# A change to a kernel

A Trainium2 kernel in Tile. Each change is traced through the code before it is run; then its result is given, and at the end why.

## The inputs

From the reference program:

~~~python
kernel_name = 'mk_cond_resid_d1_seqx_r4_1c5ae6'
~~~

The reference program's inputs, by name, type and shape:

~~~text
x: float32 [128, 64, 256]
cond_1024: float32 [128, 256]
L0_cond_w_q: float32 [256, 256]
L0_cond_b_q: float32 [256]
L0_cond_w_k: float32 [256, 256]
L0_cond_b_k: float32 [256]
L0_cond_w_v: float32 [256, 256]
L0_cond_b_v: float32 [256]
L0_cond_w_o: float32 [256, 256]
L0_cond_b_o: float32 [256]
L0_cond_w_f1: float32 [256, 1024]
L0_cond_b_f1: float32 [1024]
L0_cond_w_f2: float32 [1024, 256]
L0_cond_b_f2: float32 [256]
L0_cond_w_ada: float32 [256, 1536]
L0_cond_b_ada: float32 [1536]
~~~

## The kernel

This version passes the check below.

~~~python
import heapq
import math
from contextlib import ExitStack
import concourse.bass as bass
import concourse.tile as tile
from concourse import mybir
from concourse.masks import make_identity
from concourse._compat import with_exitstack
F32 = mybir.dt.float32
AF = mybir.ActivationFunctionType
ALU = mybir.AluOpType
AX = mybir.AxisListType
MAXT = 0.9999899864196777
A = math.atanh(MAXT)
EPS = 1e-7
EPS2 = EPS * EPS
LN_EPS = 1e-6
SCL = 2.0**-16
RSCL = 2.0**-8
SMALL = 0.25
TANH_M = 7.90531110763549805**2
TANH_A = [
    -2.76076847742355e-16, 2.00018790482477e-13, -8.60467152213735e-11, 5.12229709037114e-08,
    1.48572235717979e-05, 6.37261928875436e-04, 4.89352455891786e-03,
]
TANH_B = [1.19825839466702e-06, 1.18534705686654e-04, 2.26843463243900e-03, 4.89352518554385e-03]
def _beta(a, b):
    return math.exp(math.lgamma(a) + math.lgamma(b) - math.lgamma(a + b))
class Buf:
    def __init__(self, ap, tag, bufs, space):
        self.ap, self.tag, self.bufs, self.space = ap, tag, bufs, space
        self.psum = space == "psum"
        self.log = []
        self.users = 0
        self.seq = None
class Op:
    __slots__ = ("ways", "eng", "fn", "occ", "key", "deps", "bufs", "n", "start", "end", "nbytes")
class Plan:
    def __init__(self, nc, tc):
        self.nc, self.tc = nc, tc
        self.ops, self.byname, self.tags = [], {}, {}
        self.key = 0
        self.open = None
    def tile(self, pool, shape, tag, name, bufs, dtype=F32, space="sbuf"):
        ap = pool.tile(shape, dtype, tag=tag, name=name, bufs=bufs)
        b = Buf(ap, tag, bufs, space)
        self.byname[ap.tensor.name] = b
        t = self.tags.setdefault(tag, [])
        b.seq = len(t)
        t.append(b)
        return ap
    def region(self, ap):
        b = self.byname.get(ap.tensor.name)
        if b is None:
            return None
        dims = ap.ap
        step = dims[0][0]
        off = int(ap.offset)
        full = b.ap.ap[0][0]
        p0, lo = divmod(off, full)
        hi = lo + 1 + sum(s * (n - 1) for s, n in dims[1:])
        if b.psum:
            lo, hi = lo // 512 * 512, (hi + 511) // 512 * 512
        return b, p0, p0 + dims[0][1], lo, hi
    def add(self, ways, ins, outs, reserve=(), nbytes=0):
        if self.open is not None:
            (eng, fn, occ, lat, _), = ways
            assert eng == self.open[0]
            self.open[1].append(fn)
            self.open[2] += occ
            self.open[3].extend(ins)
            self.open[4].extend(outs)
            self.open[5] = lat
            return
        op = Op()
        op.ways, op.eng, op.key, op.nbytes = ways, ways[0][0], (self.key, len(self.ops)), nbytes
        op.deps, op.bufs, op.n, op.fn = set(), [], len(self.ops), None
        seen = set()
        for ap, write in [(a, False) for a in ins] + [(a, True) for a in outs]:
            r = self.region(ap)
            if r is None:
                continue
            b, p0, p1, lo, hi = r
            if b.tag in ("ja", "jd"):
                continue
            for q0, q1, l, h, w, o in b.log:
                if o is not op and p0 < q1 and q0 < p1 and lo < h and l < hi:
                    if write or w or (b.psum and (len(ways) > 1 or len(o.ways) > 1 or o.eng != op.eng)):
                        op.deps.add(o)
            b.log.append((p0, p1, lo, hi, write, op))
            if id(b) not in seen:
                seen.add(id(b))
                op.bufs.append(b)
        for ap in reserve:
            b = self.byname[ap.tensor.name]
            if id(b) not in seen:
                seen.add(id(b))
                op.bufs.append(b)
        for b in op.bufs:
            b.users += 1
        self.ops.append(op)
    def group(self, eng, reserve=()):
        plan = self
        class G:
            def __enter__(self):
                plan.open = [eng, [], 0.0, [], [], 0.0]
            def __exit__(self, *a):
                e, fns, occ, ins, outs, lat = plan.open
                plan.open = None
                plan.add([(e, lambda: [f() for f in fns], occ, lat, False)], ins, outs, reserve)
        return G()
    def run(self):
        ops = self.ops
        users = {}
        waits = {}
        left = {}
        for o in ops:
            waits[o] = len(o.deps)
            for d in o.deps:
                users.setdefault(d, []).append(o)
        live = {t: 0 for t in self.tags}
        nxt = {t: 0 for t in self.tags}
        started = set()
        for t in self.tags.values():
            for b in t:
                left[b] = b.users
        engines = ["PE", "DVE", "ACT", "POOL", "SP"]
        ready = {e: [] for e in engines}
        free = {e: 0.0 for e in engines}
        held_by = {"DVE": 0.0, "POOL": 0.0}
        events = []
        seq = 0
        def offer(o):
            for w in o.ways:
                heapq.heappush(ready[w[0]], (o.key, o.n, o, w))
        for o in ops:
            if not waits[o]:
                offer(o)
        now, done, dma = 0.0, 0, 0.0
        order = []
        def room(o):
            for b in o.bufs:
                if b in started:
                    continue
                if b.psum or b.tag[0] == "j":
                    if live[b.tag] + sum(1 for c in o.bufs if c.tag == b.tag and c not in started) > b.bufs:
                        return False
                elif nxt[b.tag] != b.seq or live[b.tag] >= b.bufs:
                    return False
            return True
        while done < len(ops):
            progress = False
            for e in engines:
                if free[e] > now + 1e-9:
                    continue
                held, pick = [], None
                h = ready[e]
                other = {"DVE": "POOL", "POOL": "DVE"}.get(e)
                while h:
                    it = heapq.heappop(h)
                    if it[2].fn is not None:
                        continue
                    if not room(it[2]):
                        held.append(it)
                        continue
                    if e == "DVE" and it[3][4] and held_by[other] > now + 0.05:
                        if pick is None:
                            pick = it
                        else:
                            held.append(it)
                        if len(held) < 12:
                            continue
                        break
                    if pick is not None:
                        held.append(pick)
                    pick = it
                    break
                for it in held:
                    heapq.heappush(h, it)
                if pick is None:
                    continue
                o, (o.eng, o.fn, o.occ, lat, lock) = pick[2], pick[3]
                for b in o.bufs:
                    if b not in started:
                        started.add(b)
                        live[b.tag] += 1
                        nxt[b.tag] = max(nxt[b.tag], b.seq + 1)
                o.start = now
                if lock:
                    o.start = max(now, held_by[other])
                    held_by[e] = o.start + o.occ
                free[e] = o.start + o.occ
                if o.nbytes:
                    dma = max(dma, now + 2.0) + o.nbytes / 280e3
                    o.end = dma + 1.0
                else:
                    o.end = free[e] + lat
                order.append(o)
                seq += 1
                heapq.heappush(events, (o.end, seq, 0, o))
                heapq.heappush(events, (free[e], seq, 1, None))
                progress = True
            if progress:
                continue
            if not events:
                stuck = [(o.key, o.eng, [(b.ap.tensor.name, b in started, live[b.tag]) for b in o.bufs]) for e in engines for _, _, o, _ in ready[e][:2]]
                held = {t: [b.ap.tensor.name for b in bs if b in started and left[b]] for t, bs in self.tags.items()}
                held = {t: h for t, h in held.items() if len(h) >= self.tags[t][0].bufs and len(self.tags[t]) > self.tags[t][0].bufs}
                raise RuntimeError(f"no order: {done} of {len(ops)}; {stuck} {held}")
            now = events[0][0]
            while events and events[0][0] <= now + 1e-9:
                _, _, kind, o = heapq.heappop(events)
                if kind:
                    continue
                done += 1
                for u in users.get(o, ()):
                    waits[u] -= 1
                    if not waits[u]:
                        offer(u)
                for b in o.bufs:
                    left[b] -= 1
                    if not left[b]:
                        live[b.tag] -= 1
        self.span = max(o.end for o in ops)
        self.order = order
        return order
    def issue(self):
        with self.tc.manual_schedule():
            for o in self.order:
                o.fn()
    @staticmethod
    def _n(ap):
        n = 1
        for s in ap.shape[1:]:
            n *= s
        return n
    def _ps(self, *aps):
        return any(self.byname[a.tensor.name].psum for a in aps if a.tensor.name in self.byname)
    def _dve(self, fn, n, rate, ins, lock, more=0.0):
        return ("DVE", fn, 0.068 + n / rate + more, 0.115, lock and not self._ps(*ins))
    def _pool(self, fn, occ):
        return ("POOL", fn, occ, 0.11, True)
    def _act_way(self, fn, n, more=0.0):
        return ("ACT", fn, 0.095 + n / 1240.0 + more, 0.13, False)
    def ts(self, out, in0, s1, s2=None, op0=ALU.mult, op1=None, eng="DVE"):
        n = self._n(out)
        ptr = [s for s in (s1, s2) if not isinstance(s, (int, float, type(None)))]
        kw = {} if op1 is None else {"op1": op1}
        ways = []
        for e in eng.split("/"):
            if e == "DVE":
                rate = 960.0 if self._ps(in0, out) else 1330.0
                fn = lambda: self.nc.vector.tensor_scalar(out, in0, s1, s2, op0, **kw)
                ways.append(self._dve(fn, n, rate, [in0, out], True, 0.025 * len(ptr) * (n > 64)))
            elif e == "POOL":
                if op1 is None:
                    fn = lambda: self.nc.gpsimd.tensor_scalar(out, in0, s1, 1.0, op0, ALU.mult)
                else:
                    fn = lambda: self.nc.gpsimd.tensor_scalar(out, in0, s1, s2, op0, op1)
                ways.append(self._pool(fn, 0.16 + n / 700.0))
            else:
                assert op0 == ALU.mult and op1 in (None, ALU.add)
                if op1 is None:
                    fn2 = lambda: self.nc.scalar.activation(out, in0, AF.Copy, scale=s1)
                else:
                    fn2 = lambda: self.nc.scalar.activation(out, in0, AF.Identity, scale=s1, bias=s2)
                ways.append(self._act_way(fn2, n, 0.05 * len(ptr)))
        self.add(ways, [in0] + ptr, [out])
    def tt(self, out, a, b, op, eng="DVE"):
        n = self._n(out)
        ways = []
        for e in eng.split("/"):
            if e == "DVE":
                fn = lambda: self.nc.vector.tensor_tensor(out, a, b, op)
                ways.append(self._dve(fn, n, 960.0, [a, b], True))
            else:
                fn2 = lambda: self.nc.gpsimd.tensor_tensor(out, a, b, op)
                ways.append(self._pool(fn2, 0.1 + n / 465.0))
        self.add(ways, [a, b], [out])
    def stt(self, out, a, s, b, op0, op1, accum=None):
        n = self._n(out)
        ptr = [] if isinstance(s, (int, float)) else [s]
        fn = lambda: self.nc.vector.scalar_tensor_tensor(
            out, a, s, b, op0, op1, **({} if accum is None else {"accum_out": accum})
        )
        more = 0.05 * len(ptr) * (n > 64) + (0.0 if accum is None else 0.07)
        self.add(
            [self._dve(fn, n, 960.0, [a, b], True, more)], [a, b] + ptr, [out] + ([] if accum is None else [accum])
        )
    def recip(self, out, a):
        n = self._n(out)
        self.add([self._dve(lambda: self.nc.vector.reciprocal(out, a), n, 150.0, [a], False)], [a], [out])
    def reduce(self, out, a):
        fn = lambda: self.nc.vector.tensor_reduce(out, a, AX.X, ALU.add)
        self.add([self._dve(fn, self._n(a), 960.0, [a], False)], [a], [out])
    def copy(self, out, a, eng="DVE"):
        n = self._n(out)
        ways = []
        for e in eng.split("/"):
            if e == "DVE":
                rate = 960.0 if self._ps(a) else 1330.0
                ways.append(self._dve(lambda: self.nc.vector.tensor_copy(out, a), n, rate, [a], True))
            else:
                ways.append(self._act_way(lambda: self.nc.scalar.activation(out, a, AF.Copy), n))
        self.add(ways, [a], [out])
    def bn(self, out, a):
        self.add([self._dve(lambda: self.nc.vector.bn_stats(out, a), self._n(a), 960.0, [a], False)], [a], [out])
    def act(self, out, a, func, scale=1.0, bias=None, accum=None):
        n = self._n(out)
        ptr = [s for s in (scale, bias) if s is not None and not isinstance(s, (int, float))]
        kw = {}
        if bias is not None:
            kw["bias"] = bias
        if accum is not None:
            kw["accum_out"] = accum
        fn = lambda: self.nc.scalar.activation(out, a, func, scale=scale, **kw)
        more = 0.04 * len(ptr) + (0.093 if accum is not None else 0.0)
        self.add([self._act_way(fn, n, more)], [a] + ptr, [out] + ([] if accum is None else [accum]))
    def mm(self, out, lhsT, rhs, start, stop):
        n, k = self._n(rhs), lhsT.shape[0]
        occ = 2 * max(n / 1200.0 + 0.002, 0.11) if k == 128 else 0.066 if k == 64 else 0.041
        fn = lambda: self.nc.tensor.matmul(out, lhsT=lhsT, rhs=rhs, start=start, stop=stop)
        self.add([("PE", fn, occ, 0.2, False)], [lhsT, rhs], [out])
    def tr(self, out, a, ident):
        self.add([("PE", lambda: self.nc.tensor.transpose(out, a, ident), 0.12, 0.2, False)], [a, ident], [out])
    def dma(self, out, in_, nbytes, after=None):
        fn = lambda: self.nc.sync.dma_start(out=out, in_=in_)
        self.add([("SP", fn, 0.5, 0.0, False)], [in_], [out], nbytes=nbytes)
        if after is not None:
            self.ops[-1].deps.add(after)
        return self.ops[-1]
@with_exitstack
def kernel_body(
    ctx: ExitStack,
    tc: tile.TileContext,
    x: bass.AP,
    cond: bass.AP,
    w_q: bass.AP,
    b_q: bass.AP,
    w_k: bass.AP,
    b_k: bass.AP,
    w_v: bass.AP,
    b_v: bass.AP,
    w_o: bass.AP,
    b_o: bass.AP,
    w_f1: bass.AP,
    b_f1: bass.AP,
    w_f2: bass.AP,
    b_f2: bass.AP,
    w_ada: bass.AP,
    b_ada: bass.AP,
    out: bass.AP,
):
    nc = tc.nc
    P = 128
    B, S, D = x.shape
    H = 16
    HD = D // H
    FF = w_f1.shape[1]
    NJ = FF // P
    NT = B * S // P
    G = 4
    NG = NT // G
    R = _beta(HD / 2, 0.5) / _beta(D / 2, 0.5)
    assert S == 64 and D == 256 and NT % G == 0 and G % 4 == 0
    assert math.sqrt(H) / R < 1.0
    const = ctx.enter_context(tc.tile_pool(name="const", bufs=1))
    wk = ctx.enter_context(tc.tile_pool(name="wk", bufs=2))
    sm = ctx.enter_context(tc.tile_pool(name="sm", bufs=2))
    dr = ctx.enter_context(tc.tile_pool(name="dr", bufs=1, space=bass.MemoryType.DRAM))
    ps = ctx.enter_context(tc.tile_pool(name="ps", bufs=4, space=bass.MemoryType.PSUM))
    pl = Plan(nc, tc)
    def T(shape, tag, name, bufs=2):
        return pl.tile(wk, shape, tag, name, bufs)
    def C(shape, name):
        return pl.tile(const, shape, name, name, 1)
    def small(shape, tag, bufs=2):
        return pl.tile(sm, shape, tag, tag, bufs)
    def bank(name):
        return pl.tile(ps, [P, 512], "bank", name, 4, space="psum")
    def dbl(name):
        return pl.tile(ps, [P, 1024], "dbl", name, 2, space="psum")
    nc.scalar.preload_act_table_set("natural_log_exp_and_others")
    ident = C([P, P], "ident")
    make_identity(nc, ident)
    ones = C([P, 1], "ones")
    nc.vector.memset(ones, 1.0)
    par = C([P, 2], "par")
    nc.vector.tensor_reduce(
        par, ident.rearrange("p (g e s) -> p e g s", e=2, s=HD), AX.XY, ALU.add
    )
    ves = [C([P, 2, H, HD + 1], f"ve{k}") for k in range(2)]
    for v in ves:
        nc.vector.memset(v, R)
    x_t = x.rearrange("(i a) s d -> (a s) i d", a=2)
    out_t = out.rearrange("(i a) s d -> (a s) i d", a=2)
    KB = 1024
    xs = {}
    def load_x(g):
        t = T([P, G, D], "x", f"x{g}", 2)
        for h in range(G // 4):
            i0 = g * G + 4 * h
            pl.dma(t[:, 4 * h : 4 * h + 4, :], x_t[:, i0 : i0 + 4, :], 512 * KB, wrote if g else None)
        xs[g] = t
    def rsqrt_core(o, ss, tag, room=0):
        shape = list(ss.shape)
        room = [P, max(shape[1], room)] if len(shape) == 2 else shape
        e = small(room, tag + "e", 2)[:, : shape[1]]
        pl.act(e, ss, AF.Ln)
        pl.act(e, e, AF.Exp, scale=-0.5)
        t = small(room, tag + "t", 2)[:, : shape[1]]
        pl.tt(t, e, ss, ALU.mult)
        pl.stt(t, t, -0.5, e, ALU.mult, ALU.mult)
        pl.stt(o, t, 1.5, e, ALU.add, ALU.mult)
    def rsqrt_scaled(ss, tag):
        shape = list(ss.shape)
        m = small(shape, tag + "m", 2)
        pl.ts(m, ss, EPS2, SCL, ALU.max, ALU.mult)
        o = small(shape, tag + "o", 2)
        rsqrt_core(o, m, tag)
        return o
    def clip_factor(o, ss, tag):
        r = rsqrt_scaled(ss, tag)
        pl.ts(o, r, A * RSCL, 1.0, ALU.mult, ALU.min)
    def norm_scalars(st, tag, n, s, o, vv, room=0):
        def sc(k, bufs=1):
            return small([P, max(n, room)], tag + k, bufs)[:, :n]
        sm_, df, sv = sc("sm"), sc("df"), sc("sv")
        pl.tt(sm_, st[:, :, 1], st[:, :, 4], ALU.add)
        pl.tt(df, st[:, :, 1], st[:, :, 4], ALU.subtract)
        pl.tt(sv, st[:, :, 2], st[:, :, 5], ALU.add)
        s2 = sc("s2")
        pl.tt(s2, sm_, sm_, ALU.mult)
        pl.tt(df, df, df, ALU.mult)
        pl.stt(sv, df, D / 4.0, sv, ALU.mult, ALU.add)
        pl.stt(vv, s2, D / 4.0, sv, ALU.mult, ALU.add)
        m, rn = sc("m"), sc("rn")
        pl.ts(m, vv, EPS2, SCL, ALU.max, ALU.mult)
        rsqrt_core(rn, m, tag + "rn", room)
        nn, l1, l2, c, mm_, z = sc("nn"), sc("l1"), sc("l2"), sc("c"), sc("mm"), sc("z")
        pl.stt(nn, m, RSCL / SCL, rn, ALU.mult, ALU.mult)
        pl.ts(mm_, m, 1.0 / SCL, SMALL * SMALL, ALU.mult, ALU.min)
        pl.ts(nn, nn, MAXT, None, ALU.min)
        pl.ts(z, mm_, 1.0 / 11, None, ALU.mult)
        pl.act(l1, nn, AF.Ln, scale=1.0, bias=ones)
        pl.act(l2, nn, AF.Ln, scale=-1.0, bias=ones)
        for k in range(4, 0, -1):
            pl.stt(z, z, 1.0 / (2 * k + 1), mm_, ALU.add, ALU.mult)
        pl.tt(l1, l1, l2, ALU.subtract)
        pl.stt(l1, l1, 0.5 * RSCL, rn, ALU.mult, ALU.mult)
        pl.stt(z, z, 1.0, l1, ALU.add, ALU.subtract)
        pl.stt(z, nn, SMALL, z, ALU.is_lt, ALU.mult)
        pl.tt(c, z, l1, ALU.add)
        q, rq = sc("q"), sc("rq")
        pl.tt(q, c, c, ALU.mult)
        pl.stt(q, q, 1.0 / D, sv, ALU.mult, ALU.mult)
        pl.ts(q, q, LN_EPS, None, ALU.add)
        rsqrt_core(rq, q, tag + "rq", room)
        pl.tt(s, c, rq, ALU.mult)
        pl.stt(o, sm_, -0.5, s, ALU.mult, ALU.mult)
    def mobius_scalars(x2, wp, xpd, tag):
        def sc(k, bufs=1):
            return small([P, G], tag + k, bufs)
        p2 = wp[:, 1, :]
        r = rsqrt_scaled(wp, tag + "r")
        f, m = sc("f"), sc("m")
        pl.ts(f, r[:, 0, :], A * RSCL, 1.0, ALU.mult, ALU.min)
        pl.tt(m, f, f, ALU.mult)
        pl.tt(m, m, p2, ALU.mult)
        pl.ts(m, m, TANH_M, None, ALU.min)
        a_, b_ = TANH_A, TANH_B
        k, d = sc("k"), sc("d")
        pl.stt(k, m, a_[1] / a_[0], m, ALU.add, ALU.mult)
        pl.stt(d, m, b_[1] / b_[0], m, ALU.add, ALU.mult)
        for c in a_[2:6]:
            pl.stt(k, k, c / a_[0], m, ALU.add, ALU.mult)
        pl.stt(d, d, b_[2] / b_[0], m, ALU.add, ALU.mult)
        pl.ts(d, d, b_[3] / b_[0], b_[0] / a_[0], ALU.add, ALU.mult)
        rd = sc("rd")
        pl.recip(rd, d)
        pl.stt(k, k, a_[6] / a_[0], rd, ALU.add, ALU.mult)
        pl.tt(k, k, f, ALU.mult)
        pl.stt(k, r[:, 1, :], RSCL, k, ALU.mult, ALU.min)
        y2, xy = sc("y2"), sc("xy")
        pl.tt(y2, k, k, ALU.mult)
        pl.tt(y2, y2, p2, ALU.mult)
        pl.tt(xy, k, xpd, ALU.mult)
        t1, den = sc("t1"), sc("den")
        pl.stt(t1, xy, 2.0, y2, ALU.mult, ALU.add)
        pl.tt(den, x2, y2, ALU.mult)
        pl.stt(den, xy, 2.0, den, ALU.mult, ALU.add)
        pl.ts(den, den, 1.0, EPS, ALU.add, ALU.max)
        rq = sc("rq")
        pl.recip(rq, den)
        a, b = sc("a", 2), sc("b", 2)
        pl.stt(a, t1, 1.0, rq, ALU.add, ALU.mult)
        pl.stt(b, x2, 1.0, k, ALU.subtract, ALU.mult)
        pl.stt(b, b, -1.0, rq, ALU.mult, ALU.mult)
        return a, b
    cond_sb = T([P, D], "z", "cond_sb", 2)
    pl.dma(cond_sb, cond, 128 * KB)
    wada = [T([P, 6 * D], "u", f"wada{c}", 2) for c in range(2)]
    for k in range(2):
        for c in range(2):
            cols = slice(0, 512) if k == 0 else slice(512, 6 * D)
            pl.dma(wada[c][:, cols], w_ada[c * P : (c + 1) * P, cols], (256 + 256 * k) * KB)
        if k == 0:
            load_x(0)
            bada = []
            for n in range(3):
                t = T([P, 512], "hT", f"bada{n}", NJ + 1)
                pl.dma(t, b_ada[n * 512 : (n + 1) * 512].partition_broadcast(P), 256 * KB)
                bada.append(t)
    wqkv = C([P, 2, 3 * D], "wqkv")
    bqkv = C([P, 3 * D], "bqkv")
    wo = C([P, 2, D], "wo")
    bo = C([P, D], "bo")
    w1 = C([P, 2, FF], "w1")
    b1 = C([P, NJ], "b1")
    w2 = C([P, NJ, D], "w2")
    b2 = C([P, D], "b2")
    condT = T([P, 2, B], "kT", "condT", 2)
    cps = bank("cps")
    with pl.group("PE"):
        for c in range(2):
            pl.tr(cps[:, c * B : (c + 1) * B], cond_sb[:, c * P : (c + 1) * P], ident)
    pl.copy(condT.rearrange("p c b -> p (c b)"), cps[:, : 2 * B])
    ada = T([P, 6 * D], "pt", "ada", 1)
    ada_d = pl.tile(dr, [B, 6 * D], "ada_d", "ada_d", 1)
    for n in range(3):
        aps = bank(f"aps{n}")
        with pl.group("PE"):
            for c in range(2):
                pl.mm(aps, condT[:, c, :], wada[c][:, n * 512 : (n + 1) * 512], c == 0, c == 1)
        for h in range(2):
            k = 2 * n + h
            part = slice(h * D, (h + 1) * D)
            one = 1.0 if k in (1, 4) else 0.0
            pl.stt(ada[:, k * D : (k + 1) * D], aps[:, part], one, bada[n][:, part], ALU.add, ALU.add)
        wrote = pl.dma(ada_d[:, n * 512 : (n + 1) * 512], ada[:, n * 512 : (n + 1) * 512], 256 * KB)
        if n == 0:
            first = wrote
            for k, (w, b) in enumerate(((w_q, b_q), (w_k, b_k), (w_v, b_v))):
                pl.dma(wqkv[:, :, k * D : (k + 1) * D], w.rearrange("(c p) f -> p c f", p=P), 256 * KB, first)
                pl.dma(bqkv[:, k * D : (k + 1) * D], b.partition_broadcast(P), 128 * KB, first)
    pl.dma(wo, w_o.rearrange("(c p) f -> p c f", p=P), 256 * KB, wrote)
    pl.dma(bo, b_o.partition_broadcast(P), 128 * KB, wrote)
    pl.dma(b1, b_f1.rearrange("(j p) -> p j", p=P), 4 * KB, wrote)
    pl.dma(b2, b_f2.partition_broadcast(P), 128 * KB, wrote)
    def load_w1():
        pl.dma(w1, w_f1.rearrange("(c p) f -> p c f", p=P), 1024 * KB, wrote)
    def load_w2():
        pl.dma(w2, w_f2.rearrange("(j p) f -> p j f", p=P), 1024 * KB, wrote)
    def rows(dst, i0, n, k0, nk):
        for a in range(2):
            src = bass.AP(
                ada_d.tensor, ada_d.offset + (2 * i0 + a) * 6 * D + k0 * D,
                [[0, S], [2 * 6 * D, n], [1, nk * D]],
            )
            pl.dma(dst[a * S : (a + 1) * S], src, S * n * nk * D * 4)
    def modulated(src, l0, i0, s, o, k0, tag):
        y = T([P, 4, D], "y" + tag[0], f"y{tag}", 1)
        nss = small([P, 4], "nss" + tag[0])
        for t in range(4):
            pl.ts(y[:, t, :], src[:, l0 + t, :], s[:, t : t + 1], o[:, t : t + 1], ALU.mult, ALU.add, eng="ACT/DVE")
        for h in range(2):
            hs_ = slice(2 * h, 2 * h + 2)
            md = T([P, 2, 2 * D], "md" + tag[0], f"md{tag}{h}", 2)
            rows(md, i0 + 2 * h, 2, k0, 2)
            pl.tt(y[:, hs_, :], y[:, hs_, :], md[:, :, D : 2 * D], ALU.mult)
            pl.tt(y[:, hs_, :], y[:, hs_, :], md[:, :, 0:D], ALU.add, eng="POOL")
        for t in range(4):
            j = T([P, D], "ja", f"jy{tag}{t}", 1)
            pl.act(j, y[:, t, :], AF.Square, accum=nss[:, t : t + 1])
        f = small([P, 4], "fy" + tag[0])
        clip_factor(f, nss, "cf" + tag[0])
        return y, f
    def transposed(y, tag):
        yT = T([P, 2, 512], "yT" + tag[0], f"yT{tag}", 2)
        tp = dbl(f"tp{tag}")
        with pl.group("PE", [yT]):
            for c in range(2):
                for t in range(4):
                    pl.tr(tp[:, c * 512 + t * P : c * 512 + (t + 1) * P], y[:, t, c * P : (c + 1) * P], ident)
        pl.act(yT.rearrange("p c s -> p (c s)"), tp, AF.Copy)
        return yT
    def gated(w, gt, p, x_row, w2c, p2c, xpc, tag):
        pl.tt(p, w, gt, ALU.mult)
        for t in range(2):
            j1 = T([P, D], "ja", f"j1{tag}{t}", 1)
            pl.act(j1, w[:, t, :], AF.Square, accum=w2c[:, t : t + 1])
            j2 = T([P, D], "ja", f"j2{tag}{t}", 1)
            pl.act(j2, p[:, t, :], AF.Square, accum=p2c[:, t : t + 1])
            j3 = T([P, D], "jd", f"j3{tag}{t}", 1)
            pl.stt(j3, x_row[:, t, :], 1.0, p[:, t, :], ALU.mult, ALU.mult, accum=xpc[:, t : t + 1])
    def attention_pair(l, i0, t0, yT, fy, x_g, x1, wp, xpd):
        tag = f"a{i0}"
        u = T([P, 2, 3 * D], "u", f"u{tag}", 2)
        for t in range(2):
            qk = dbl(f"qkv{tag}{t}")
            cols = slice((t0 + t) * P, (t0 + t + 1) * P)
            with pl.group("PE", [u]):
                for n0, n1_ in ((0, 512), (512, 768)):
                    for c in range(2):
                        pl.mm(qk[:, n0:n1_], yT[:, c, cols], wqkv[:, c, n0:n1_], c == 0, c == 1)
            pl.stt(u[:, t, :], qk[:, 0 : 3 * D], fy[:, t0 + t : t0 + t + 1], bqkv, ALU.mult, ALU.add)
        hs = small([P, 6, H + 1], "hs")
        for t in range(2):
            usq = T([P, 3, D], "usq", f"usq{tag}{t}", 1)
            pl.act(usq.rearrange("p a d -> p (a d)"), u[:, t, :], AF.Square)
            pl.reduce(hs[:, 3 * t : 3 * t + 3, 0:H], usq.rearrange("p a (h e) -> p a h e", e=HD))
        pl.reduce(hs[:, :, H : H + 1], hs[:, :, 0:H])
        r = rsqrt_scaled(hs.rearrange("p a h -> p (a h)"), "rh").rearrange("p (a h) -> p a h", h=H + 1)
        lim = small([P, 6, 1], "lim")
        pl.ts(lim, r[:, :, H : H + 1], R * A * RSCL, R, ALU.mult, ALU.min)
        g = small([P, 6, H], "g")
        pl.stt(g, r[:, :, 0:H], A * RSCL, lim.to_broadcast([P, 6, H]), ALU.mult, ALU.min)
        ve = ves[(i0 // 2) % 2]
        for t in range(2):
            uq = u[:, t, 0:512].rearrange("p (a e) -> p a e", e=HD)
            gq = g[:, 3 * t : 3 * t + 2, :].rearrange("p a h -> p (a h)")
            pl.tt(uq, uq, gq.unsqueeze(2).to_broadcast([P, 2 * H, HD]), ALU.mult, eng="POOL")
        for t in range(2):
            pl.tt(
                ve[:, t, :, 0:HD], u[:, t, 512:768].rearrange("p (h e) -> p h e", e=HD),
                g[:, 3 * t + 2, :].unsqueeze(2).to_broadcast([P, H, HD]), ALU.mult,
            )
        kT = T([P, 2, 2, P], "kT", f"kT{tag}", 2)
        qx = T([P, 2, 2, 2, P], "qx", f"qx{tag}", 1)
        tq = dbl(f"tq{tag}")
        tq5 = tq.rearrange("p (a t f s) -> p a t f s", a=2, t=2, f=2)
        with pl.group("PE", [kT, qx]):
            for a in range(2):
                for t in range(2):
                    for f in range(2):
                        c0 = a * 256 + f * P
                        pl.tr(tq5[:, a, t, f, :], u[:, t, c0 : c0 + P], ident)
        for e in range(2):
            pl.act(
                qx.rearrange("p t f e s -> p (t f) e s")[:, :, e, :],
                tq5[:, 0].rearrange("p t f s -> p (t f) s"), AF.Copy, scale=par[:, e : e + 1],
            )
        pl.copy(kT.rearrange("p t f s -> p (t f s)"), tq[:, 512:1024], eng="DVE/ACT")
        pt = T([P, 4, 2, 2, 2, S], "pt", f"pt{tag}", 1)
        sc = [dbl(f"sc{tag}{k}").rearrange("p (r t f n) -> p r t f n", r=2, t=2, f=2) for k in range(2)]
        with pl.group("PE", [pt]):
            for t in range(2):
                for f in range(2):
                    for b in range(2):
                        for rg in range(4):
                            rows_ = slice(32 * rg, 32 * rg + 32)
                            toks = slice(S * b, S * b + S)
                            pl.mm(sc[rg // 2][toks, rg % 2, t, f], kT[rows_, t, f, toks], qx[rows_, t, f, :, toks], True, True)
        for k in range(2):
            pl.act(
                pt[:, 2 * k : 2 * k + 2].rearrange("p r t f e s -> p (r t f e s)"),
                sc[k].rearrange("p r t f n -> p (r t f n)"), AF.Exp, scale=1.0 / math.sqrt(HD),
            )
        z = T([P, 2, 2, 8, HD], "z", f"z{tag}", 2)
        av = dbl(f"av{tag}")
        avh = av.rearrange("p (b x) -> p b x", b=2)[:, :, : 16 * (HD + 1)].rearrange("p b (t h e) -> p b t h e", t=2, h=8)
        with pl.group("PE", [z]):
            for t in range(2):
                for h in range(8):
                    rg, e = h // 2, h % 2
                    for f in range(2):
                        for b in range(2):
                            toks = slice(S * b, S * b + S)
                            f_ = f ^ b
                            pl.mm(
                                avh[S * f_ : S * f_ + S, b, t, h, :], pt[toks, rg, t, f_, e, :], ve[toks, t, 8 * f_ + h, :],
                                True, True,
                            )
        rd = small([P, 2, 2, 8, 1], "rd")
        for b in range(2):
            pl.recip(rd[:, b], avh[:, b, :, :, HD : HD + 1])
            pl.tt(z[:, :, b], avh[:, b, :, :, 0:HD], rd[:, b].to_broadcast([P, 2, 8, HD]), ALU.mult)
        zT = T([P, 2, 2, 2, S], "zT", f"zT{tag}", 1)
        tz = bank(f"tz{tag}").rearrange("p (x f s) -> p x f s", x=4, f=2)
        zf = z.rearrange("p t b h d -> p (t b) (h d)")
        with pl.group("PE", [zT]):
            for k in range(4):
                pl.tr(tz[:, k].rearrange("p f s -> p (f s)"), zf[:, k, :], ident)
        for f in range(2):
            pl.copy(zT[:, f].rearrange("p t b s -> p (t b) s"), tz[:, :, f, :], eng="ACT/DVE")
        zTf = zT.rearrange("p c t b s -> p c (t b s)")
        w = T([P, 2, D], "w", f"w{tag}", 2)
        gt = T([P, 2, D], "ga", f"ga{tag}", 2)
        rows(gt, i0, 2, 2, 1)
        wps = bank(f"wp{tag}")
        with pl.group("PE", [w]):
            for t in range(2):
                for c in range(2):
                    pl.mm(wps[:, t * D : (t + 1) * D], zTf[:, c, t * P : (t + 1) * P], wo[:, c, :], c == 0, c == 1)
        pl.tt(w, wps.rearrange("p (t d) -> p t d", t=2), bo.unsqueeze(1).to_broadcast([P, 2, D]), ALU.add)
        gated(
            w, gt, x1[:, l : l + 2, :], x_g[:, l : l + 2, :], wp[:, 0, l : l + 2], wp[:, 1, l : l + 2],
            xpd[:, l : l + 2], tag,
        )
    def attention(g):
        x_g = xs[g]
        s, o, x2 = (t[:, g * G : (g + 1) * G] for t in (s_all, o_all, x2_all))
        x1 = T([P, G, D], "x1", f"x1_{g}", 3)
        wp, xpd = small([P, 2, G], "wpa"), small([P, G], "xpa")
        for qd in range(G // 4):
            i0 = g * G + 4 * qd
            tag = f"a{i0}"
            y, fy = modulated(x_g, 4 * qd, i0, s[:, 4 * qd : 4 * qd + 4], o[:, 4 * qd : 4 * qd + 4], 0, tag)
            yT = transposed(y, tag)
            for pr in range(2):
                attention_pair(4 * qd + 2 * pr, i0 + 2 * pr, 2 * pr, yT, fy, x_g, x1, wp, xpd)
        a, b = mobius_scalars(x2, wp, xpd, "ma")
        for i in range(G):
            ax = T([P, D], "jx", f"ax{g}_{i}", 2)
            pl.ts(ax, x_g[:, i, :], a[:, i : i + 1], None, ALU.mult, eng="ACT/POOL")
            pl.stt(x1[:, i, :], x1[:, i, :], b[:, i : i + 1], ax, ALU.mult, ALU.add)
        return x1
    def mlp(g, x1):
        st = small([P, G, 6], "n2st")
        for i in range(G):
            pl.bn(st[:, i, :], x1[:, i, :])
        s, o, x2 = small([P, G], "n2s"), small([P, G], "n2o"), small([P, G], "n2vv", 3)
        norm_scalars(st, "n2", G, s, o, x2)
        p2 = T([P, G, D], "p2", f"p2_{g}", 2)
        wp, xpd = small([P, 2, G], "wpm"), small([P, G], "xpm")
        for qd in range(G // 4):
            l0 = 4 * qd
            i0 = g * G + l0
            tag = f"m{i0}"
            y, fy = modulated(x1, l0, i0, s[:, l0 : l0 + 4], o[:, l0 : l0 + 4], 3, tag)
            for t in range(4):
                pl.ts(y[:, t, :], y[:, t, :], fy[:, t : t + 1], None, ALU.mult, eng="ACT/DVE")
            yT = transposed(y, tag)
            hT = []
            hacc = [T([P, 512], "hacc", f"hacc{tag}{k}", 2) for k in range(2)]
            for j in range(NJ):
                hj = T([P, 512], "hT", f"hT{tag}{j}", NJ + 1)
                hp = bank(f"hp{tag}{j}")
                with pl.group("PE", [hj]):
                    for c in range(2):
                        pl.mm(hp, w1[:, c, j * P : (j + 1) * P], yT[:, c, :], c == 0, c == 1)
                pl.act(hj, hp, AF.Identity, bias=b1[:, j : j + 1])
                hT.append(hj)
                if j % (NJ // 2) == 0:
                    hq = T([P, NJ // 2, 512], "hq", f"hq{tag}{j}", 1)
                pl.act(hq[:, j % (NJ // 2), :], hj, AF.Square)
                if j % (NJ // 2) == NJ // 2 - 1:
                    pl.reduce(hacc[j // (NJ // 2)], hq.rearrange("p j s -> p s j"))
            pl.tt(hacc[0], hacc[0], hacc[1], ALU.add, eng="DVE/POOL")
            hn = bank(f"hn{tag}")
            with pl.group("PE"):
                for t in range(4):
                    pl.mm(hn[:, t : t + 1], hacc[0][:, t * P : (t + 1) * P], ones, True, True)
            fh = small([P, 4], "fh")
            clip_factor(fh, hn[:, 0:4], "ch")
            for k in range(2):
                f = T([P, 2, D], "f", f"f{tag}{k}", 2)
                gt = T([P, 2, D], "gm", f"gm{tag}{k}", 2)
                rows(gt, i0 + 2 * k, 2, 5, 1)
                fp = bank(f"fp{tag}{k}")
                for t in range(2):
                    tt_ = 2 * k + t
                    with pl.group("PE", [f]):
                        for j in range(NJ):
                            pl.mm(fp[:, t * D : (t + 1) * D], hT[j][:, tt_ * P : (tt_ + 1) * P], w2[:, j, :], j == 0, j == NJ - 1)
                for t in range(2):
                    tt_ = 2 * k + t
                    pl.stt(f[:, t, :], fp[:, t * D : (t + 1) * D], fh[:, tt_ : tt_ + 1], b2, ALU.mult, ALU.add)
                l = l0 + 2 * k
                gated(
                    f, gt, p2[:, l : l + 2, :], x1[:, l : l + 2, :], wp[:, 0, l : l + 2], wp[:, 1, l : l + 2],
                    xpd[:, l : l + 2], f"{tag}{k}",
                )
        a, b = mobius_scalars(x2, wp, xpd, "mm")
        for i in range(G):
            if i % 2 == 0:
                xr = T([P, 2, D], "xr", f"xr{g}_{i}", 2)
                pl.dma(xr, x_t[:, g * G + i : g * G + i + 2, :], 256 * KB, wrote)
            bx = T([P, D], "jx", f"bx{g}_{i}", 2)
            pl.stt(bx, x1[:, i, :], a[:, i : i + 1], xr[:, i % 2, :], ALU.mult, ALU.add)
            pl.stt(p2[:, i, :], p2[:, i, :], b[:, i : i + 1], bx, ALU.mult, ALU.add)
            if i % 4 == 3:
                i0 = g * G + i - 3
                pl.dma(out_t[:, i0 : i0 + 4, :], p2[:, i - 3 : i + 1, :], 512 * KB)
    s_all, o_all, x2_all = C([P, NT], "s_all"), C([P, NT], "o_all"), C([P, NT], "x2_all")
    def statistics(i0, i1, tile_of):
        st = T([P, 512], "hacc", f"n1st{i0}", 2)[:, : 6 * (i1 - i0)].rearrange("p (i k) -> p i k", k=6)
        for i in range(i0, i1):
            pl.bn(st[:, i - i0, :], tile_of(i))
        norm_scalars(st, "n1", i1 - i0, *(t[:, i0:i1] for t in (s_all, o_all, x2_all)), NT - 4 * G)
    def passing(i):
        if i % 2 == 0:
            t = passing.t = T([P, 2, D], "hT", f"xp{i}", NJ + 1)
            pl.dma(t, x_t[:, i : i + 2, :], 256 * KB, wrote)
        return passing.t[:, i % 2, :]
    LAG = 2.5
    for g in range(NG):
        pl.key = g
        if g == 0:
            statistics(0, G, lambda i: xs[0][:, i, :])
            load_w1()
            load_w2()
        else:
            load_x(g)
        x1 = attention(g)
        if g == 0:
            pl.key = 0.5
            statistics(G, 4 * G, passing)
            statistics(4 * G, NT, passing)
        pl.key = g + LAG
        mlp(g, x1)
    pl.run()
    pl.issue()
    kernel_body.plan = pl
_INS = ["x", "cond_1024"] + [
    "L0_cond_" + n
    for n in (
        "w_q b_q w_k b_k w_v b_v w_o b_o w_f1 b_f1 w_f2 b_f2 w_ada b_ada".split()
    )
]
def kernel(**inputs):
    import numpy as _np
    import concourse.bacc as _bacc
    import concourse.tile as _tile
    from concourse import mybir as _mybir
    from concourse.bass_utils import run_bass_kernel_spmd as _run
    nc = _bacc.Bacc("TRN2", target_bir_lowering=False, num_devices=1)
    arrays, args = {}, []
    for name in _INS:
        a = _np.ascontiguousarray(inputs[name])
        arrays[f"in_{name}_dram"] = a
        args.append(
            nc.dram_tensor(
                f"in_{name}_dram", a.shape, _mybir.dt.from_np(a.dtype), kind="ExternalInput"
            ).ap()
        )
    shape = tuple(inputs["x"].shape)
    args.append(nc.dram_tensor("out_0_dram", shape, _mybir.dt.float32, kind="ExternalOutput").ap())
    with _tile.TileContext(nc) as tc:
        kernel_body(tc, *args)
    r = _run(nc, [arrays], core_ids=[0])
    return r.results[0]["out_0_dram"]
~~~

## The check

Each version is built for the chip and then run in the instruction-level simulator with its race detector on. The run must end, and the outputs must be finite and agree with the reference within bounds. A version can fail by a data race, a semaphore race, a deadlock, NaN or inf, wrong values, a read of memory that it has not written, or a refusal by the build. The simulator fills memory that was never written with NaN and refuses most reads of bytes that still belong to an earlier tile. Tile gives a tile its slot at its first write; tiles of one tag take their slots in the order in which the code first writes them, while other ready work may be reordered; a deadlock over slots is found when the kernel is built.

## Change 1, to the kernel above

~~~diff
--- before.py
+++ after.py
@@ -191,8 +191,8 @@
                     held_by[e] = o.start + o.occ
                 free[e] = o.start + o.occ
                 if o.nbytes:
-                    dma = max(dma, now + 2.0) + o.nbytes / 280e3
-                    o.end = dma + 1.0
+                    dma = max(dma, now + 2.2) + o.nbytes / 250e3
+                    o.end = dma + 0.3
                 else:
                     o.end = free[e] + lat
                 order.append(o)
@@ -318,7 +318,9 @@
         self.add([self._act_way(fn, n, more)], [a] + ptr, [out] + ([] if accum is None else [accum]))
     def mm(self, out, lhsT, rhs, start, stop):
         n, k = self._n(rhs), lhsT.shape[0]
-        occ = 2 * max(n / 1200.0 + 0.002, 0.11) if k == 128 else 0.066 if k == 64 else 0.041
+        occ = 2 * max(n / 1200.0 + 0.002, 0.11) if k == 128 else 0.03
+        if k == 128 and self._n(lhsT) == 32:
+            occ = 0.25
         fn = lambda: self.nc.tensor.matmul(out, lhsT=lhsT, rhs=rhs, start=start, stop=stop)
         self.add([("PE", fn, occ, 0.2, False)], [lhsT, rhs], [out])
     def tr(self, out, a, ident):
@@ -385,6 +387,9 @@
     make_identity(nc, ident)
     ones = C([P, 1], "ones")
     nc.vector.memset(ones, 1.0)
+    ones32, mean32 = C([P, 32], "ones32"), C([P, 1], "mean32")
+    nc.vector.memset(ones32, 1.0)
+    nc.vector.memset(mean32, 1.0 / 32)
     par = C([P, 2], "par")
     nc.vector.tensor_reduce(
         par, ident.rearrange("p (g e s) -> p e g s", e=2, s=HD), AX.XY, ALU.add
@@ -400,7 +405,7 @@
         t = T([P, G, D], "x", f"x{g}", 2)
         for h in range(G // 4):
             i0 = g * G + 4 * h
-            pl.dma(t[:, 4 * h : 4 * h + 4, :], x_t[:, i0 : i0 + 4, :], 512 * KB, wrote if g else None)
+            pl.dma(t[:, 4 * h : 4 * h + 4, :], x_t[:, i0 : i0 + 4, :], 512 * KB, rows.last if g else None)
         xs[g] = t
     def rsqrt_core(o, ss, tag, room=0):
         shape = list(ss.shape)
@@ -497,20 +502,17 @@
         pl.stt(b, x2, 1.0, k, ALU.subtract, ALU.mult)
         pl.stt(b, b, -1.0, rq, ALU.mult, ALU.mult)
         return a, b
-    cond_sb = T([P, D], "z", "cond_sb", 2)
+    cond_sb = T([P, D], "z", "cond_sb", 1)
     pl.dma(cond_sb, cond, 128 * KB)
-    wada = [T([P, 6 * D], "u", f"wada{c}", 2) for c in range(2)]
-    for k in range(2):
-        for c in range(2):
-            cols = slice(0, 512) if k == 0 else slice(512, 6 * D)
-            pl.dma(wada[c][:, cols], w_ada[c * P : (c + 1) * P, cols], (256 + 256 * k) * KB)
-        if k == 0:
-            load_x(0)
-            bada = []
-            for n in range(3):
-                t = T([P, 512], "hT", f"bada{n}", NJ + 1)
-                pl.dma(t, b_ada[n * 512 : (n + 1) * 512].partition_broadcast(P), 256 * KB)
-                bada.append(t)
+    wada, bada, behind = [], [], []
+    for n, w in ((0, 512), (1, 1024)):
+        wada.append([T([P, w], "yTm" if n else "hT", f"wada{n}{c}", 2 if n else NJ + 1) for c in range(2)])
+    for n in range(3):
+        bada.append(T([P, 512], "hT", f"bada{n}", NJ + 1))
+    for c in range(2):
+        pl.dma(wada[0][c], w_ada[c * P : (c + 1) * P, 0:512], 256 * KB)
+    load_x(0)
+    pl.dma(bada[0], b_ada[0:512].partition_broadcast(P), 256 * KB)
     wqkv = C([P, 2, 3 * D], "wqkv")
     bqkv = C([P, 3 * D], "bqkv")
     wo = C([P, 2, D], "wo")
@@ -519,45 +521,55 @@
     b1 = C([P, NJ], "b1")
     w2 = C([P, NJ, D], "w2")
     b2 = C([P, D], "b2")
-    condT = T([P, 2, B], "kT", "condT", 2)
+    for k, (w, b) in enumerate(((w_q, b_q), (w_k, b_k), (w_v, b_v))):
+        pl.dma(wqkv[:, :, k * D : (k + 1) * D], w.rearrange("(c p) f -> p c f", p=P), 256 * KB)
+        pl.dma(bqkv[:, k * D : (k + 1) * D], b.partition_broadcast(P), 128 * KB)
+    for c in range(2):
+        behind.append(pl.dma(wada[1][c], w_ada[c * P : (c + 1) * P, 512 : 6 * D], 512 * KB))
+    for n in (1, 2):
+        behind.append(pl.dma(bada[n], b_ada[n * 512 : (n + 1) * 512].partition_broadcast(P), 256 * KB))
+    condT = T([P, 2, B], "kT", "condT", 1)
     cps = bank("cps")
     with pl.group("PE"):
         for c in range(2):
             pl.tr(cps[:, c * B : (c + 1) * B], cond_sb[:, c * P : (c + 1) * P], ident)
     pl.copy(condT.rearrange("p c b -> p (c b)"), cps[:, : 2 * B])
     ada = T([P, 6 * D], "pt", "ada", 1)
-    ada_d = pl.tile(dr, [B, 6 * D], "ada_d", "ada_d", 1)
+    parts = {}
+    for k0, nk in ((0, 2), (2, 1), (3, 2), (5, 1)):
+        parts[k0] = pl.tile(dr, [B, nk * D], f"ada_d{k0}", f"ada_d{k0}", 1)
     for n in range(3):
         aps = bank(f"aps{n}")
         with pl.group("PE"):
             for c in range(2):
-                pl.mm(aps, condT[:, c, :], wada[c][:, n * 512 : (n + 1) * 512], c == 0, c == 1)
+                w = wada[0][c] if n == 0 else wada[1][c][:, (n - 1) * 512 : n * 512]
+                pl.mm(aps, condT[:, c, :], w, c == 0, c == 1)
         for h in range(2):
             k = 2 * n + h
             part = slice(h * D, (h + 1) * D)
             one = 1.0 if k in (1, 4) else 0.0
             pl.stt(ada[:, k * D : (k + 1) * D], aps[:, part], one, bada[n][:, part], ALU.add, ALU.add)
-        wrote = pl.dma(ada_d[:, n * 512 : (n + 1) * 512], ada[:, n * 512 : (n + 1) * 512], 256 * KB)
-        if n == 0:
-            first = wrote
-            for k, (w, b) in enumerate(((w_q, b_q), (w_k, b_k), (w_v, b_v))):
-                pl.dma(wqkv[:, :, k * D : (k + 1) * D], w.rearrange("(c p) f -> p c f", p=P), 256 * KB, first)
-                pl.dma(bqkv[:, k * D : (k + 1) * D], b.partition_broadcast(P), 128 * KB, first)
-    pl.dma(wo, w_o.rearrange("(c p) f -> p c f", p=P), 256 * KB, wrote)
-    pl.dma(bo, b_o.partition_broadcast(P), 128 * KB, wrote)
-    pl.dma(b1, b_f1.rearrange("(j p) -> p j", p=P), 4 * KB, wrote)
-    pl.dma(b2, b_f2.partition_broadcast(P), 128 * KB, wrote)
-    def load_w1():
-        pl.dma(w1, w_f1.rearrange("(c p) f -> p c f", p=P), 1024 * KB, wrote)
-    def load_w2():
-        pl.dma(w2, w_f2.rearrange("(j p) f -> p j f", p=P), 1024 * KB, wrote)
+            if k in (1, 2, 4, 5):
+                k0 = k - 1 if k in (1, 4) else k
+                part = parts[k0]
+                pl.dma(part, ada[:, k0 * D : (k + 1) * D], (k - k0 + 1) * 128 * KB)
+    def load_rest():
+        pl.dma(wo, w_o.rearrange("(c p) f -> p c f", p=P), 256 * KB, rows.last)
+        pl.dma(bo, b_o.partition_broadcast(P), 128 * KB, rows.last)
+        pl.dma(w1, w_f1.rearrange("(c p) f -> p c f", p=P), 1024 * KB, rows.last)
+        pl.dma(b1, b_f1.rearrange("(j p) -> p j", p=P), 4 * KB, rows.last)
+        pl.dma(w2, w_f2.rearrange("(j p) f -> p j f", p=P), 1024 * KB, rows.last)
+        pl.dma(b2, b_f2.partition_broadcast(P), 128 * KB, rows.last)
     def rows(dst, i0, n, k0, nk):
         for a in range(2):
-            src = bass.AP(
-                ada_d.tensor, ada_d.offset + (2 * i0 + a) * 6 * D + k0 * D,
-                [[0, S], [2 * 6 * D, n], [1, nk * D]],
-            )
-            pl.dma(dst[a * S : (a + 1) * S], src, S * n * nk * D * 4)
+            part = parts[k0]
+            src = bass.AP(part.tensor, part.offset + (2 * i0 + a) * nk * D, [[0, S], [2 * nk * D, n], [1, nk * D]])
+            op = pl.dma(dst[a * S : (a + 1) * S], src, S * n * nk * D * 4)
+            if i0 == 2 and a == 1 and rows.last is None:
+                rows.last = op
+                for o in behind:
+                    o.deps.add(op)
+    rows.last = None
     def modulated(src, l0, i0, s, o, k0, tag):
         y = T([P, 4, D], "y" + tag[0], f"y{tag}", 1)
         nss = small([P, 4], "nss" + tag[0])
@@ -625,7 +637,7 @@
                 ve[:, t, :, 0:HD], u[:, t, 512:768].rearrange("p (h e) -> p h e", e=HD),
                 g[:, 3 * t + 2, :].unsqueeze(2).to_broadcast([P, H, HD]), ALU.mult,
             )
-        kT = T([P, 2, 2, P], "kT", f"kT{tag}", 2)
+        kT = T([P, 2, 2, P], "kT", f"kT{tag}", 1)
         qx = T([P, 2, 2, 2, P], "qx", f"qx{tag}", 1)
         tq = dbl(f"tq{tag}")
         tq5 = tq.rearrange("p (a t f s) -> p a t f s", a=2, t=2, f=2)
@@ -656,7 +668,7 @@
                 pt[:, 2 * k : 2 * k + 2].rearrange("p r t f e s -> p (r t f e s)"),
                 sc[k].rearrange("p r t f n -> p (r t f n)"), AF.Exp, scale=1.0 / math.sqrt(HD),
             )
-        z = T([P, 2, 2, 8, HD], "z", f"z{tag}", 2)
+        z = T([P, 2, 2, 8, HD], "z", f"z{tag}", 1)
         av = dbl(f"av{tag}")
         avh = av.rearrange("p (b x) -> p b x", b=2)[:, :, : 16 * (HD + 1)].rearrange("p b (t h e) -> p b t h e", t=2, h=8)
         with pl.group("PE", [z]):
@@ -732,7 +744,8 @@
                 pl.ts(y[:, t, :], y[:, t, :], fy[:, t : t + 1], None, ALU.mult, eng="ACT/DVE")
             yT = transposed(y, tag)
             hT = []
-            hacc = [T([P, 512], "hacc", f"hacc{tag}{k}", 2) for k in range(2)]
+            hsum = bank(f"hsum{tag}")
+            hq = []
             for j in range(NJ):
                 hj = T([P, 512], "hT", f"hT{tag}{j}", NJ + 1)
                 hp = bank(f"hp{tag}{j}")
@@ -741,16 +754,19 @@
                         pl.mm(hp, w1[:, c, j * P : (j + 1) * P], yT[:, c, :], c == 0, c == 1)
                 pl.act(hj, hp, AF.Identity, bias=b1[:, j : j + 1])
                 hT.append(hj)
-                if j % (NJ // 2) == 0:
-                    hq = T([P, NJ // 2, 512], "hq", f"hq{tag}{j}", 1)
-                pl.act(hq[:, j % (NJ // 2), :], hj, AF.Square)
-                if j % (NJ // 2) == NJ // 2 - 1:
-                    pl.reduce(hacc[j // (NJ // 2)], hq.rearrange("p j s -> p s j"))
-            pl.tt(hacc[0], hacc[0], hacc[1], ALU.add, eng="DVE/POOL")
+                q = T([P, 512], "hq", f"hq{tag}{j}", 5)
+                pl.act(q, hj, AF.Square)
+                hq.append(q)
+                if j % 4 == 3:
+                    with pl.group("PE"):
+                        for k in range(4):
+                            pl.mm(hsum[32 * k : 32 * k + 32, :], ones32, hq[j - 3 + k], j == 3, j == NJ - 1)
+            hacc = T([P, 512], "hacc", f"hacc{tag}", 1)
+            pl.copy(hacc, hsum, eng="DVE/ACT")
             hn = bank(f"hn{tag}")
             with pl.group("PE"):
                 for t in range(4):
-                    pl.mm(hn[:, t : t + 1], hacc[0][:, t * P : (t + 1) * P], ones, True, True)
+                    pl.mm(hn[:, t : t + 1], hacc[:, t * P : (t + 1) * P], mean32, True, True)
             fh = small([P, 4], "fh")
             clip_factor(fh, hn[:, 0:4], "ch")
             for k in range(2):
@@ -775,7 +791,7 @@
         for i in range(G):
             if i % 2 == 0:
                 xr = T([P, 2, D], "xr", f"xr{g}_{i}", 2)
-                pl.dma(xr, x_t[:, g * G + i : g * G + i + 2, :], 256 * KB, wrote)
+                pl.dma(xr, x_t[:, g * G + i : g * G + i + 2, :], 256 * KB, rows.last)
             bx = T([P, D], "jx", f"bx{g}_{i}", 2)
             pl.stt(bx, x1[:, i, :], a[:, i : i + 1], xr[:, i % 2, :], ALU.mult, ALU.add)
             pl.stt(p2[:, i, :], p2[:, i, :], b[:, i : i + 1], bx, ALU.mult, ALU.add)
@@ -783,30 +799,31 @@
                 i0 = g * G + i - 3
                 pl.dma(out_t[:, i0 : i0 + 4, :], p2[:, i - 3 : i + 1, :], 512 * KB)
     s_all, o_all, x2_all = C([P, NT], "s_all"), C([P, NT], "o_all"), C([P, NT], "x2_all")
+    BATCH = 6 * G
     def statistics(i0, i1, tile_of):
-        st = T([P, 512], "hacc", f"n1st{i0}", 2)[:, : 6 * (i1 - i0)].rearrange("p (i k) -> p i k", k=6)
+        st = small([P, BATCH, 6], "n1st", 1)[:, : i1 - i0, :]
         for i in range(i0, i1):
             pl.bn(st[:, i - i0, :], tile_of(i))
-        norm_scalars(st, "n1", i1 - i0, *(t[:, i0:i1] for t in (s_all, o_all, x2_all)), NT - 4 * G)
+        norm_scalars(st, "n1", i1 - i0, *(t[:, i0:i1] for t in (s_all, o_all, x2_all)), BATCH)
     def passing(i):
         if i % 2 == 0:
-            t = passing.t = T([P, 2, D], "hT", f"xp{i}", NJ + 1)
-            pl.dma(t, x_t[:, i : i + 2, :], 256 * KB, wrote)
+            t = passing.t = T([P, 2, D], "xp", f"xp{i}", 2)
+            pl.dma(t, x_t[:, i : i + 2, :], 256 * KB, rows.last)
         return passing.t[:, i % 2, :]
-    LAG = 2.5
+    LAG = 3
+    batches = {0: (1, 2), 1: (2, 5), 3: (5, 10), 8: (10, 16)}
     for g in range(NG):
         pl.key = g
         if g == 0:
             statistics(0, G, lambda i: xs[0][:, i, :])
-            load_w1()
-            load_w2()
         else:
             load_x(g)
         x1 = attention(g)
         if g == 0:
-            pl.key = 0.5
-            statistics(G, 4 * G, passing)
-            statistics(4 * G, NT, passing)
+            load_rest()
+        if g in batches:
+            pl.key = g + 0.5
+            statistics(batches[g][0] * G, batches[g][1] * G, passing)
         pl.key = g + LAG
         mlp(g, x1)
     pl.run()
~~~

### Trace

**Step 1. The hunks.**
- `run`: DMA cost constants only.
- `mm`: PE cost constants only; `k == 128 and self._n(lhsT) == 32` gives 0.25.
- New constants `ones32` [128,32] and `mean32` [128,1] with memsets.
- `load_x`: the extra dependency becomes `rows.last` instead of `wrote`.
- Start: `cond_sb` tag `z` with 1 slot; `wada` moves from tag `u` to `hT` and `yTm`; `behind` is a list of DMAs.
- QKV weight DMAs move earlier; `condT` has 1 slot; `ada_d` is split into `parts[0,2,3,5]`.
- `wo`, `bo`, `w1`, `b1`, `w2`, `b2` DMAs move into `load_rest()`.
- `rows` reads `parts[k0]`, sets `rows.last`, and adds dependencies to `behind`.
- `kT` and `z` get 1 slot.
- MLP: `hsum` bank, `hq` [128,512] with 5 slots, `hacc` with 1 slot, `hn` uses `mean32`.
- `xr` uses `rows.last`.
- Statistics: `BATCH`, tags `n1st` and `xp`, `batches`, LAG 3, and the call of `load_rest()`.

**Step 2. Start tiles.** B = 128, D = 256, FF = 1024 (1024 KB of `w1`), so NJ = 8, NT = 64, G = 4, NG = 16. Tag `hT` has 9 slots. Sequence 0,1 are `wada00`, `wada01`, and 2,3,4 are `bada0..2`, written in that order. Tag `yTm` has 2 slots of 4 KiB; `wada1c` is [128,1024] fp32, exactly 4 KiB. Slices: n = 1 gives columns 0:512 of `wada[1]`, n = 2 gives 512:1024, matching the source columns 512:1536. These fit.

**Step 3. Does `behind` close a cycle?** `o.deps.add(op)` makes wada1 and bada1,2 wait for the row DMA with i0 = 2, a = 1. Its first occurrence is in `modulated` of attention(0), h = 1, k0 = 0. That DMA reads `parts[0]`, written after k = 1 from `aps0`, `wada[0]` and `bada[0]`. None of these is in `behind`. Its destination `mda` has 2 slots and is the second such tile. `pt` of pair a0 waits for `ada` to be released, which needs the late loads, but the row DMA needs no `pt`. There is no cycle.

**Step 4. The parts.** k = 1 writes `ada[:, 0:512]` to `parts[0]` [128,512]; k = 2 writes 512:768 to `parts[2]`; k = 4 writes 768:1280 to `parts[3]`; k = 5 writes 1280:1536 to `parts[5]`. The callers pass (0,2), (2,1), (3,2), (5,1), the same keys and widths. In `region`, a source starts at row 2·i0+a, at most 125, and overlaps the whole-tile write at partitions 0..128, so the read-after-write edge is recorded. The row step 2·nk·D reaches row 127 for i0 = 62, a = 1. In bounds.

**Step 5. Column-tiled sums.** At j = 3 the four matmuls put `ones32` (K = 128, M = 32) times `hq[0..3]` into partitions 0, 32, 64 and 96 with start set. At j = 7 they add `hq[4..7]` without start and with stop. Could one start erase another quadrant? The Trainium skill's PSUM page states the clear covers the 2 KiB bank on the written quadrants only. Each start owns its quadrant, and the second group follows the first through the log. The next matmul `hn` sums 128 partitions of `hacc` with 1/32, which gives each quadrant's sum once. Values are right. `hsum` is one bank, 512 fp32.

**Step 6. Slots of `hq`.** Four live plus one ahead makes 5; q5 needs a slot released by the j = 3 group, which needs only q0..q3 and a bank. A bank held by `hp` drains into an already reserved `hj`. No loop appears.

**Step 7. Statistics.** Group 1 comes from batch 0, groups 2–4 from g = 1, groups 5–9 from g = 3, and 10–15 from g = 8. Each is recorded before its attention. The largest batch is 6·4 = 24 columns, equal to `BATCH`. Is `rows.last` set by then? It is set inside attention(0), before `passing`, `load_rest` and load_x(1).

**Step 8. Moved loads: who writes `wo` and `bo` before the first read?** Formerly `pl.dma(wo, ...)` stood ahead of the group loop. Now it stands in `load_rest`, called after `x1 = attention(g)` for g = 0. Inside attention(0), `attention_pair` records `pl.mm(wps[...], zTf[...], wo[:, c, :], ...)` and `pl.tt(w, wps..., bo.unsqueeze(1)...)`, for pairs i0 = 0 and 2.

`Plan.add` makes dependencies only on entries already in `b.log`. When the matmul for a0 is added, the log of `wo` is empty, so it gets no edge to a DMA. When the `wo` DMA is added afterwards with write True, it finds both pairs' reads in the log and depends on them: a write after read. The computed order is therefore always matmul a0, matmul a2, then the load. The priority key cannot reverse it, and `issue` emits `self.order` as it stands.

`wo` and `bo` are constants with tags of their own and no other writer. So group 0's output projection reads a tile without any earlier write.

**Step 9. The other members of `load_rest`.** `w1`, `b1`, `w2` and `b2` are first read in mlp(0), recorded after `load_rest()`. They are ordered correctly. `wqkv` and `bqkv` are recorded before the loop. Only `wo` and `bo` are late.

**Step 10. Space.** `hq` grows 2 KiB and `xp` adds 4 KiB, while `hacc`, `z` and `kT` each give back 2 KiB and the `n1` scalars shrink from 48 columns to 24. The net change is small.

**Step 11. Weighing.** The planner should find an order, since the inverted edge is acyclic. The fault of step 8 holds on every schedule: the first pairs read `wo` and `bo` before any write. It should be met as a read of unwritten memory, ahead of NaN reaching the output (E would be the same bytes seen later). The forecast is G.

Verdict before the run: it reads memory that it has not written, or goes out of bounds (chance of passing: 3 in 100).

### Result

The version read memory that it had not written, or went out of bounds.

~~~text
RuntimeError: Attempt to read data for sbuf tensor wo_98 (id: 24) accessed memory that's uninitialized
~~~

## Trying a fix

Step 8 already found this fault: the message's `wo_98` is the constant `wo`, read by the output projection of `attention(0)` before `load_rest()` records its load. `bo` has the same slip. Both loads must be recorded before `attention(0)` reads the tiles, here before the loop; `behind` still holds them until the row DMA.

~~~diff
--- before.py
+++ after.py
@@ -529,4 +529,6 @@
     for n in (1, 2):
         behind.append(pl.dma(bada[n], b_ada[n * 512 : (n + 1) * 512].partition_broadcast(P), 256 * KB))
+    behind.append(pl.dma(wo, w_o.rearrange("(c p) f -> p c f", p=P), 256 * KB))
+    behind.append(pl.dma(bo, b_o.partition_broadcast(P), 128 * KB))
     condT = T([P, 2, B], "kT", "condT", 1)
     cps = bank("cps")
@@ -555,6 +557,4 @@
                 pl.dma(part, ada[:, k0 * D : (k + 1) * D], (k - k0 + 1) * 128 * KB)
     def load_rest():
-        pl.dma(wo, w_o.rearrange("(c p) f -> p c f", p=P), 256 * KB, rows.last)
-        pl.dma(bo, b_o.partition_broadcast(P), 128 * KB, rows.last)
         pl.dma(w1, w_f1.rearrange("(c p) f -> p c f", p=P), 1024 * KB, rows.last)
         pl.dma(b1, b_f1.rearrange("(j p) -> p j", p=P), 4 * KB, rows.last)
~~~

The projection and the addition of `bo` now find the writes in the log and wait for them. The row DMA that releases `behind` needs only `parts[0]` and a slot of `mda`, neither of which needs `wo` or `bo`, so no cycle arises. No tile or byte is added. What remains is a fault the early stop hid, in the column-tiled `hsum` or in the slot order of later groups; both look sound by the code. Chance of passing: 88 in 100.

The patched version passed the check.

The run confirms that the patched version passes; it was not run on a chip. The patch cures the fault: the reads of `wo` and `bo` now wait for their loads. Both loads still wait for the same row DMA, through `behind` instead of `rows.last`, so only their place in `load_rest()` is given up. No run tested the move of `bo` alone. The printed code shows no other late load.

## Why change 1 failed

The rule comes from the code: `Plan.add` makes a dependency only on entries already in `b.log`, so a read recorded before the write becomes the thing the write waits for. Before the change, recording the load ahead of the group loop protected the projection.

A chip would be harmed too: by the code, the output projection of group 0 is emitted before its weights are loaded and would multiply whatever the SBUF held (not run).

The trace in hindsight. Step 8 decided it. Recounting gives NJ = 8, NT = 64, NG = 16, top row 127, 24 statistics columns and 48 before. The failing result settled the doubt in step 11, whether the planner finds an order: the kernel was built and reached a read in the simulator. The pass of the patched version, which leaves them unchanged, bears out the column-tiled sums of step 5; it also shows that the dependencies of step 3, now with two more loads in `behind`, close no cycle.

To carry over. When a load moves in a kernel whose planner derives dependencies from recording order, compare the place where it is recorded with the first recorded read of each tensor it fills, one tensor at a time. A load recorded after the read is ordered behind it, whatever its priority.
